# A change to a kernel

A Trainium2 kernel in Tile. Each change is traced through the code before it is run; then its result is given, and at the end why.

## The inputs

From the reference program:

~~~python
kernel_name = 'mk_adj_preln_d4_adj_64_70db6f'
~~~

The reference program's inputs, by name, type and shape:

~~~text
x: float32 [4096, 64]
adj: float32 [4096, 4096]
L0_gnn_intent_embeds: float32 [4096, 32]
L0_gnn_W_sp: float32 [6, 64, 32]
L0_gnn_a_sp: float32 [6, 64]
L0_gnn_W_int: float32 [2, 64, 32]
L0_gnn_a_int: float32 [2, 64]
L0_gnn_W_out: float32 [256, 64]
L0_gnn_a_out: float32 [128]
L1_gnn_r: float32 [1]
L1_gnn_w_att: float32 [128, 1]
L1_gnn_b_att: float32 [1]
L2_gnn_W: float32 [128, 64]
L2_gnn_b: float32 [64]
L3_gnn_weight: float32 [64, 64]
L3_gnn_bias: float32 [64]
~~~

## The kernel

This version passes the check below. Parts that the changes do not touch are left out, as marked.

~~~python
import math
from itertools import zip_longest
from contextlib import ExitStack, contextmanager
import concourse.bass as bass
import concourse.tile as tile
from concourse import bass_isa, mybir
from concourse.masks import make_identity
from concourse._compat import with_exitstack
F32 = mybir.dt.float32
BF16 = mybir.dt.bfloat16
F16 = mybir.dt.float16
F8 = mybir.dt.float8e4
# ... lines 13 to 19 left out
PSUM = bass.MemoryType.PSUM
DRAM = bass.MemoryType.DRAM
RMAX = bass_isa.ReduceOp.max
P = 128
N = 4096
NB = N // P
D = 64
G = 512
NG = N // G
GB = G // P
# ... lines 30 to 34 left out
MIN_NORM = 1e-15
PROJ_EPS = 0.004
CLIP = 1.0 - 1e-7
# ... lines 38 to 54 left out
NS = HW // G
# ... lines 56 to 89 left out
):
# ... lines 91 to 97 left out
    HO = NH * O
    D1 = D + 1
    cpool = ctx.enter_context(tc.tile_pool(name="const", bufs=1))
    npool = ctx.enter_context(tc.tile_pool(name="nodes", bufs=1))
    spool = ctx.enter_context(tc.tile_pool(name="small", bufs=2))
# ... lines 103 to 113 left out
    one_t = const(1.0, "one_t")
# ... lines 115 to 130 left out
    def layernorm_relu():
        with tc.tile_pool(name="ln", bufs=1) as wide:
# ... lines 133 to 142 left out
        nc.scalar.activation(var, var, AF.Sqrt, bias=eps_t, scale=1.0 / D)
# ... lines 144 to 147 left out
        ps = pool.tile([P, G], F32, name="tr", tag="misc")
# ... lines 149 to 152 left out
        ps = pool.tile([P, G], F32, name="row", tag="misc")
# ... lines 154 to 163 left out
        ps = ps_pool.tile([P, GB, width], F32, name="sumsT", tag="misc")
# ... lines 165 to 217 left out
        nc.scalar.activation(dst, t, AF.Exp, scale=1.0 - ALPHA)
    with ExitStack() as l0:
# ... lines 220 to 240 left out
        with ExitStack() as ha:
            hp = ha.enter_context(tc.tile_pool(name="heads", bufs=1))
            work = ha.enter_context(tc.tile_pool(name="hwork", bufs=2))
            ps_acc = ha.enter_context(tc.tile_pool(name="ps_acc", bufs=6, space=PSUM))
# ... lines 245 to 324 left out
            for g in range(NG):
# ... lines 326 to 355 left out
                for b in range(GB):
                    pt = ps.tile([P, NH // 2, P], F32, name="pairsT", tag="misc")
# ... lines 358 to 393 left out
        with ExitStack() as oa:
            hp = oa.enter_context(tc.tile_pool(name="outatt", bufs=1))
            work = oa.enter_context(tc.tile_pool(name="owork", bufs=2))
            ps_acc = oa.enter_context(tc.tile_pool(name="ps_oacc", bufs=2, space=PSUM))
# ... lines 398 to 427 left out
    with ExitStack() as l1:
        lp = l1.enter_context(tc.tile_pool(name="l1", bufs=1))
        wide = l1.enter_context(tc.tile_pool(name="l1wide", bufs=2))
        work = l1.enter_context(tc.tile_pool(name="l1work", bufs=3))
        ps_acc = l1.enter_context(tc.tile_pool(name="ps_vacc", bufs=2, space=PSUM))
        ps_dist = l1.enter_context(tc.tile_pool(name="ps_dist", bufs=2, space=PSUM))
        ps = l1.enter_context(tc.tile_pool(name="ps_l1", bufs=2, space=PSUM))
        KA = D + 2
        def scalar_tile(name):
            return lp.tile([P, 1], F32, name=name)
        rt, rabs, sqc, cc = (scalar_tile(n) for n in ("rt", "rabs", "sqc", "cc"))
# ... lines 439 to 473 left out
        pc = lp.tile([P, NB], F32, name="pc")
        nc.vector.tensor_scalar(pc, a, cneg, 1.0, ALU.mult, ALU.add)
        pm = lp.tile([P, NB], F32, name="pm")
        nc.vector.tensor_scalar(pm, pc, MIN_NORM, None, ALU.max)
        zn = norm_of(a, "zn")
        nc.vector.tensor_scalar(zn, zn, sqc, None, ALU.mult)
        zr = small("zr")
        nc.vector.reciprocal(zr, zn)
        nc.vector.tensor_scalar(zn, zn, CLIP, None, ALU.min)
        la, lb = small("la"), small("lb")
        nc.scalar.activation(la, zn, AF.Ln, bias=one_t, scale=1.0)
# ... lines 485 to 489 left out
        nrb = dot(h, wab[:, 1:2, :].to_broadcast([P, NB, D]), "nrb")
# ... lines 491 to 499 left out
        for dst, scale, fill in (
            (XA, 1.0, lambda t: (nc.vector.memset(t[:, :, D], 1.0),
                                 nc.vector.tensor_copy(t[:, :, D + 1], a))),
            (LDn, m2c, lambda t: (nc.vector.memset(t[:, :, D], 1.0),
                                  nc.vector.tensor_scalar(t[:, :, D + 1], a, c2, None, ALU.mult))),
            (LDs, -2.0, lambda t: (nc.vector.tensor_copy(t[:, :, D], a),
                                   nc.vector.memset(t[:, :, D + 1], 1.0))),
        ):
            aug = wide.tile([P, NB, KA], F32, name="aug", tag="wide")
# ... lines 509 to 616 left out
    with ExitStack() as l2:
        lp = l2.enter_context(tc.tile_pool(name="l2", bufs=1))
        work = l2.enter_context(tc.tile_pool(name="l2work", bufs=2))
        ps_acc = l2.enter_context(tc.tile_pool(name="ps_nacc", bufs=2, space=PSUM))
        ps = l2.enter_context(tc.tile_pool(name="ps_l2", bufs=3, space=PSUM))
# ... lines 622 to 669 left out
    with ExitStack() as l3:
        lp = l3.enter_context(tc.tile_pool(name="l3", bufs=1))
        work = l3.enter_context(tc.tile_pool(name="l3work", bufs=3))
        ps_acc = l3.enter_context(tc.tile_pool(name="ps_sacc", bufs=2, space=PSUM))
        ps = l3.enter_context(tc.tile_pool(name="ps_l3", bufs=2, space=PSUM))
# ... lines 675 to 689 left out
        after = lp.tile([P, P], BF16, name="after")
# ... lines 691 to 707 left out
        for g in range(NG):
            acc = ps_acc.tile([D, G], F32, name="sacc", tag="sacc")
            later = None
            for q in reversed(range(NQ)):
# ... lines 712 to 714 left out
                for t in reversed(range(JT)):
# ... lines 716 to 722 left out
                    if j > 0:
                        now = work.tile([P, G], BF16, name="later", tag="later")
# ... lines 725 to 774 left out
):
# ... lines 776 to 782 left out
    HO = NH * O
# ... lines 784 to 788 left out
    npool = ctx.enter_context(tc.tile_pool(name="nodes", bufs=1))
    spool = ctx.enter_context(tc.tile_pool(name="small", bufs=2))
# ... lines 791 to 804 left out
    one_t = const(1.0, "one_t")
# ... lines 806 to 812 left out
        for bs in halves:
# ... lines 814 to 827 left out
    def in_order():
# ... lines 829 to 832 left out
        last = {}
# ... lines 834 to 865 left out
    def inverse_root(name, v, pool):
        y, t = (pool.tile([P, v.shape[1]], F32, name=n, tag=n) for n in (name, name + "t"))
        nc.vector.tensor_scalar(
            y.bitcast(I32), v.bitcast(I32), -0.5, ROOT_BITS, ALU.mult, ALU.add
        )
        for _ in range(3):
            nc.gpsimd.tensor_tensor(t, y, y, ALU.mult)
            nc.gpsimd.tensor_tensor(t, t, v, ALU.mult)
            nc.gpsimd.tensor_scalar(t, t, -0.5, 1.5, ALU.mult, ALU.add)
            nc.gpsimd.tensor_tensor(y, y, t, ALU.mult)
        return y
    def norm_steps(bs, wide, tag, act=True, beside=(False,)):
        nb = bs.stop - bs.start
        hb = h[:, bs]
        mean = small("ln_mean", NB // 2)[:, 0:nb]
        nc.vector.tensor_reduce(mean, x[:, bs], AX.X, ALU.add)
        yield False
        nc.vector.tensor_scalar(mean, mean, 1.0 / D, None, ALU.mult)
        nc.vector.tensor_tensor(hb, x[:, bs], over(mean, D), ALU.subtract)
        yield False
        sq = wide.tile([P, nb, D], F32, name="ln_sq", tag=tag)
        if act:
            nc.scalar.activation(sq, hb, AF.Square)
        else:
            nc.vector.tensor_tensor(sq, hb, hb, ALU.mult)
        yield act
        var = small("ln_var", NB // 2)[:, 0:nb]
        nc.vector.tensor_reduce(var, sq, AX.X, ALU.add)
        if beside[0]:
            nc.gpsimd.tensor_scalar(var, var, 1.0 / D, LN_EPS, ALU.mult, ALU.add)
            yield True
            var = inverse_root("ln_root", var, wide)
            yield True
            yield True
        else:
            nc.scalar.activation(var, var, AF.Sqrt, bias=eps_t, scale=1.0 / D)
            yield True
            nc.vector.reciprocal(var, var)
        nc.vector.scalar_tensor_tensor(hb, hb, 0.0, over(var, D), ALU.max, ALU.mult)
        yield False
    def layernorm_relu(pool=None, tag="wide"):
        with ExitStack() as ln:
            wide = pool or ln.enter_context(tc.tile_pool(name="ln", bufs=2))
# ... lines 909 to 912 left out
        ps = pool.tile([P, G], F32, name="tr", tag="misc")
# ... lines 914 to 917 left out
        ps = pool.tile([P, G], F32, name="row", tag="misc")
# ... lines 919 to 928 left out
        ps = ps_pool.tile([P, GB, width], F32, name="sumsT", tag="misc")
# ... lines 930 to 942 left out
    with ExitStack() as l0:
# ... lines 944 to 1028 left out
        def transfers_after(src, *pairs):
            ins = nc.gpsimd.tensor_copy(tick.bitcast(src.dtype)[:, 0 : src.shape[1]], src)
# ... lines 1031 to 1156 left out
        with ExitStack() as pa:
            hp = pa.enter_context(tc.tile_pool(name="prep", bufs=1))
# ... lines 1159 to 1165 left out
            pm = ps.tile([P, HO], F32, name="pmh", tag="misc")
# ... lines 1167 to 1195 left out
            rows = spool.tile([P, 1], F32, name="rows")
# ... lines 1197 to 1202 left out
            now = value_tiles()
# ... lines 1204 to 1291 left out
        with ExitStack() as ha:
            hp = ha.enter_context(tc.tile_pool(name="heads", bufs=2))
# ... lines 1294 to 1296 left out
            ps_acc = ha.enter_context(tc.tile_pool(name="ps_acc", bufs=1, space=PSUM))
# ... lines 1298 to 1335 left out
            for hf in range(2):
# ... lines 1337 to 1345 left out
                for hd in range(NH):
                    first = hd == 0
# ... lines 1348 to 1361 left out
                    coming = iter(())
# ... lines 1363 to 1365 left out
                    if hf == 0 and hd + 1 < NH:
# ... lines 1367 to 1369 left out
                        now = value_tiles()
                        coming = value_steps(hd + 1, *now, zt, free[2])
                    elif hf == 0 or hd + 1 < NH:
                        now = value_tiles()
# ... lines 1374 to 1389 left out
                    def add_up(acc, values, moving, start, stop):
                        for k in range(NS):
                            ins = nc.tensor.matmul(
# ... lines 1393 to 1399 left out
                    def empty_rows():
# ... lines 1401 to 1403 left out
                        pf = ps.tile([P, GB, NS, NH], F32, name="pf", tag="misc")
# ... lines 1405 to 1422 left out
                    for j0 in range(0, NB, 2):
# ... lines 1424 to 1446 left out
                        def inside(of_b):
                            for i, j in enumerate(range(j0, j0 + 2)):
                                for n, (acc, y) in enumerate(parts):
                                    if (acc is accB) not in of_b:
                                        continue
                                    ins = add_up(
# ... lines 1453 to 1455 left out
                                        start=j == 0 and (n == 0 or acc is not parts[n - 1][0]),
                                        stop=j == NB - 1
                                        and (acc is not accB or n == len(parts) - 2 - spatial),
                                    )
                            return ins
# ... lines 1461 to 1463 left out
                        elif j0 == 0 and not first:
# ... lines 1465 to 1467 left out
                        for i, j in enumerate(range(j0, j0 + 2)):
                            for c in range(2):
                                cs = slice(c * O, (c + 1) * O)
# ... lines 1471 to 1485 left out
                        if first and j0 == 4:
                            dm = ps.tile([P, G], F32, name="dm", tag="misc")
                        if first and j0 >= 4:
# ... lines 1489 to 1500 left out
                        if first and j0 == NB - 6:
                            assert counted == NB
                            with behind(*done_at):
                                empty_rows()
                        if j0 == 0 and not first:
# ... lines 1506 to 1508 left out
                        if hf == 0 and first and j0 // 2 < NB // 4:
                            with behind(sums, *done_at):
# ... lines 1511 to 1517 stand in the diff
                        if j0 >= 2 and pending:
                            next(pending, None)
# ... lines 1520 to 1541 left out
                    def finish_unit(hf=hf, hd=hd, ev=ev, fme=fme):
# ... lines 1543 to 1547 left out
                        def by_block(s):
                            pt = ps.tile([P, GB, NS, O], F32, name="pt", tag="misc")
                            for b in range(GB):
                                nc.tensor.transpose(
                                    pt[:, b].rearrange("p k o -> p (k o)"),
# ... lines 1553 to 1555 left out
                            return pt
# ... lines 1557 to 1560 left out
                        pt, pt1 = by_block(0), by_block(1)
                        rd2 = work.tile([P, HB], F32, name="rd2", tag="rd2")
                        nc.vector.tensor_reduce(grouped(rd), pt[:, :, :, 0:3], AX.X, ALU.add)
                        nc.vector.tensor_reduce(grouped(rd2), pt[:, :, :, 3:6], AX.X, ALU.add)
# ... lines 1565 to 1568 left out
                        pt = by_block(2)
                        nc.vector.tensor_tensor(rd, rd, wh, ALU.mult)
                        nc.vector.tensor_tensor(rd, rd, rd2, ALU.subtract)
# ... lines 1572 to 1619 left out
                        if final:
                            extremes(1, slice(HB, NB - GB))
                        product(NS - 1)
                    pending = finish_unit()
            for _ in pending:
                pass
            with in_order():
                scores_row(1)
                extremes(2, slice(NB - GB, NB))
# ... lines 1629 to 1632 left out
        lq = ctx.enter_context(tc.tile_pool(name="l1", bufs=1))
        KX = 8
        KA = D + KX
        def scalar_tile(name):
            return lq.tile([P, 1], F32, name=name)
        rt, rabs, sqc, cc = (scalar_tile(n) for n in ("rt", "rabs", "sqc", "cc"))
# ... lines 1639 to 1642 left out
        def radii():
            nc.vector.scalar_tensor_tensor(rabs, rt, -1.0, rt, ALU.mult, ALU.max)
            nc.vector.reciprocal(sqc, rabs)
            nc.vector.tensor_tensor(cc, rt, rt, ALU.mult)
            nc.vector.reciprocal(cc, cc)
            nc.vector.tensor_tensor(c2, cc, cc, ALU.mult)
            nc.vector.tensor_scalar(m2c, cc, -2.0, None, ALU.mult)
            nc.vector.tensor_scalar(s2c, sqc, math.sqrt(2.0) * DIST_S, None, ALU.mult)
# ... lines 1651 to 1654 left out
            nc.vector.tensor_copy(ident16, ident)
# ... lines 1656 to 1662 left out
        a, pc, pm, pinv, pabs, left, nrb = (
            lq.tile([P, NB], F32, name=n) for n in ("a", "pc", "pm", "pinv", "pabs", "left", "nrb")
# ... lines 1665 to 1667 left out
        XC, XH, LC, LH = (
            t.bitcast(F16)[0:rows, i * N : (i + 1) * N]
            for t in (XA_all, LD_all)
            for i, rows in enumerate((P, KA))
        )
        C_XH, C_XL, C_XH2, C_EX, C_XH3, C_EL = 0, D, 2 * D, 3 * D, 3 * D + KX, 4 * D + KX
        ident16 = lq.tile([P, P], F16, name="ident16")
        MOV = lq.tile([P, N], BF16, name="MOV")
# ... lines 1676 to 1682 stand in the diff
            def scal(name):
                return work.tile([P, n], F32, name=name, tag=name, bufs=1)
            t = fat("hh")
            nc.scalar.activation(t, hb, AF.Square)
            ab, pcb, pib, pab = a[:, bs], pc[:, bs], pinv[:, bs], pabs[:, bs]
            nc.vector.tensor_reduce(ab, t, AX.X, ALU.add)
            yield False
# ... lines 1690 to 1715 stand in the diff
            e16 = work.tile([P, n, 2, 2], F16, name="e16", tag="e16", bufs=1)
            en = ef.rearrange("p i b -> p b i")
            nc.vector.tensor_copy(e16[:, :, :, 0], en)
            nc.vector.tensor_tensor(e16[:, :, :, 1], en, e16[:, :, :, 0], ALU.subtract)
# ... lines 1720 to 1739 stand in the diff
                    t, hb, wab[:, i : i + 1, :].to_broadcast([P, n, D]), ALU.mult
                )
                nc.vector.tensor_reduce(dst[:, bs], t, AX.X, ALU.add)
                yield False
            nc.vector.tensor_tensor(la, la, lb, ALU.subtract)
            nc.vector.scalar_tensor_tensor(la, la, 0.5, zr, ALU.mult, ALU.mult)
            nc.vector.tensor_tensor(left[:, bs], left[:, bs], la, ALU.mult)
            nc.vector.tensor_tensor(nrb[:, bs], nrb[:, bs], la, ALU.mult)
            nc.vector.tensor_scalar(nrb[:, bs], nrb[:, bs], bt, -1.0, ALU.add, ALU.mult)
# ... lines 1749 to 1753 left out
        def layer1_sides(bs, bank, aug):
            for b0 in range(bs.start, bs.stop, OB):
                sides = (XC, C_XL, P), (LC, C_XH, P), (XH, C_XH2, KA), (LH, C_XH3, KA)
                for dst, c, cols in sides:
# ... lines 1758 to 1767 stand in the diff
            tmp = lq.tile([P, n], F32, name="ptmp")
            lr_d = dram.tile([3, n * P], BF16, name="lr_d")
            nc.vector.tensor_copy(tmp, left[:, bs])
            for c in range(3):
                nc.vector.tensor_copy(p16[:, c], tmp)
# ... lines 1773 to 1779 stand in the diff
            nc.sync.dma_start(lr_d.rearrange("c (b p) -> (c b) p", b=n), rows)
            for r in range(0, 2 * O, O):
                nc.sync.dma_start(MOV[r : r + 3, bs.start * P : bs.stop * P], lr_d)
        HO2 = N // 4
        NK = HO2 // G
# ... lines 1785 to 1790 stand in the diff
            ps_acc = ob.enter_context(tc.tile_pool(name="ps_oacc", bufs=6, space=PSUM))
            ps = ob.enter_context(tc.tile_pool(name="ps_omisc", bufs=2, space=PSUM))
            vals = who[:, :, 0:D]
# ... lines 1794 to 1800 left out
            YB = hp.tile([P, NB, 2, D], F16, name="YBo")
            YC = hp.tile([P, NB, 2, D], F16, name="YCo")
# ... lines 1803 to 1806 left out
            YCn = hp.tile([P, NB // 8, 2, 2 * D], F16, name="YCn")
            negated = []
            aug = hp.tile([P, NB, C_EL + KX], F16, name="aug")
            meano = hp.tile([P, NK, 2, D], F16, name="meano")
# ... lines 1811 to 1824 left out
            for u in range(4):
                us = slice(u % 2 * HO2, (u % 2 + 1) * HO2)
# ... lines 1827 to 1832 left out
            psv = ps.tile([P, 8, D], F32, name="psv", tag="misc")
# ... lines 1834 to 1916 left out
            def finish_unit(u, evs, between=lambda: None):
# ... lines 1918 to 1960 left out
                for k, nm in enumerate(moved):
                    b0 = u * OB + k * GB
# ... lines 1963 to 1965 left out
            for u in range(4):
# ... lines 1967 to 1973 left out
                for q in range(NQ):
# ... lines 1975 to 1977 left out
                    for t in range(0, JT, 2):
# ... lines 1979 to 1992 left out
                        B2.append(B)
                        if t:
# ... lines 1995 to 2000 left out
                            if u == 1 and j0 == 2:
                                with behind(kept.ins):
                                    nc.gpsimd.memset(MOV, 0.0)
                        products = [(accB, YB[:, j0 : j0 + 2], B), (accC, YC[:, j0 : j0 + 2], C)]
                        if whole:
                            products[1] = accC, YC[:, j0 : j0 + 2], edges.bitcast(F8)
                            yn = YCn[:, j0 // 8].rearrange("p i (s d) -> p i s d", d=D)
                            products.append((accC, yn, B))
                        for acc, Y, E in products:
                            for i in range(2):
                                for k in range(NK):
                                    sums = nc.tensor.matmul(
# ... lines 2013 to 2016 left out
                                        stop=acc is accB and j0 + i == NB - 1,
                                    )
                    with behind(sums.ins):
                        for t in range(JT):
                            j = q * JT + t
                            fl = dict(start=(j == 0), stop=(j == NB - 1))
                            for k in range(NK):
                                ks = slice(k * G, (k + 1) * G)
# ... lines 2025 to 2033 left out
                                    rhs=m[:, t, ks].bitcast(F8),
                                    **fl,
# ... lines 2036 to 2049 stand in the diff
                nc.vector.tensor_copy(evD, dd)
                em = work.tile([P, G], F16, name="emo", tag="emo", bufs=1)
                nc.vector.tensor_scalar(em, evD, 0.0, None, ALU.is_equal)
                evs = [evD]
                for k in range(NK):
                    ev = work.tile([P, G], F32, name="evB", tag="evB", bufs=NK)
                    (nc.vector.tensor_copy if k else nc.scalar.copy)(ev, accB[k])
                    evs.append(ev)
                for k in range(NK):
# ... lines 2059 to 2067 left out
                    evs.append(ev)
                pending = (u, evs)
            side = lambda: ps_acc.tile([P, OB * P], F16, name="trd", tag="acc")
            asked = []
            coming = layer1_sides(slice(0, NB - OB), side, aug)
            def ask(n=1):
                for _ in range(n):
                    asked.extend(s for s in (next(coming, None),) if s)
            def bring(copy):
                copy(*asked.pop(0))
            with in_order():
                ask()
                bring(nc.scalar.copy)
                between = iter((1, 2, 1, 1, 0))
                def beside_unit():
                    n = next(between)
                    ask(n)
                    if n == 2:
                        bring(nc.vector.tensor_copy)
# ... lines 2087 to 2112 stand in the diff
        nc.vector.tensor_reduce(way[:, 0:1], pc, AX.X, ALU.max)
        nc.vector.tensor_reduce(way[:, 1:2], pc, AX.X, ALU.min)
        nc.vector.tensor_scalar(way[:, 1:2], way[:, 1:2], -1.0, None, ALU.mult)
        nc.vector.scalar_tensor_tensor(tmp, pc, -1.0, pc, ALU.mult, ALU.min)
# ... lines 2117 to 2120 left out
        nc.vector.scalar_tensor_tensor(tmp, nrb, -1.0, nrb, ALU.mult, ALU.max)
# ... lines 2122 to 2137 left out
        nc.vector.tensor_scalar(w1, w1, 0.0, None, ALU.is_gt)
        nc.vector.tensor_copy(bad[:, 4 * NB + 2 : 4 * NB + 3], w1)
    def pairs_fast(es, VT, nodes, scales):
# ... lines 2141 to 2147 stand in the diff
        for r in range(0, 2 * O, O):
            nc.gpsimd.memset(one3[r : r + 3, :], 1.0)
# ... lines 2150 to 2157 stand in the diff
        ends, beside, seen = [], [True], set()
        edges, sig, far, accs, squares = {}, {}, {}, {}, {}
        with ExitStack() as ss:
            ps_u = ss.enter_context(tc.tile_pool(name="ps_u", bufs=2, space=PSUM))
            ps_l = ss.enter_context(tc.tile_pool(name="ps_l", bufs=2, space=PSUM))
            ps_f = ss.enter_context(tc.tile_pool(name="ps_f", bufs=2, space=PSUM))
# ... lines 2164 to 2173 left out
            def score_pair(src, tgt, b0):
                if b0 == 0:
# ... lines 2176 to 2178 left out
                for b in range(b0, b0 + 2):
# ... lines 2180 to 2183 left out
                    pls.append(pl)
                for k, pl in enumerate(pls):
                    rs = slice(k * O, (k + 1) * O)
# ... lines 2187 to 2189 left out
                for k, pl in enumerate(pls):
                    j = src * GB + b0 + k
                    nc.scalar.activation(
                        sg[:, b0 + k, :], pl, AF.Sigmoid, bias=rb[:, j : j + 1], scale=1.0
                    )
            def distance(gi, gj, b):
                if b == 0:
                    far[gi, gj] = work.tile([P, GB, G], F32, name="yt", tag="yt", bufs=3)
                js = slice((gj * GB + b) * P, (gj * GB + b + 1) * P)
# ... lines 2199 to 2201 left out
                nc.scalar.activation(
# ... lines 2203 to 2205 left out
                    bias=nb_t,
                    scale=2.0 * DIST_K / (DIST_S * DIST_S),
                )
            def square(gi, gj, b0):
                sq = work.tile([P, 2, G], F32, name="sqy", tag="sqy", bufs=3)
                nc.scalar.activation(
                    sq, far[gi, gj][:, b0 : b0 + 2, :], AF.Square, bias=fsq_t, scale=1.0
# ... lines 2213 to 2220 left out
            def weigh(gi, gj):
                for b0 in range(0, GB, 2):
                    w = sig[gj, gi][:, b0 : b0 + 2, :]
                    nc.vector.scalar_tensor_tensor(
                        w, far[gi, gj][:, b0 : b0 + 2, :], F_K3, w, ALU.add, ALU.mult
                    )
            def turn(gi, gj, t0):
                F_, v = far[gi, gj], sig[gi, gj]
                for t in range(t0, t0 + 2):
                    pf = ps_f.tile([P, G], F32, name="pf", tag="pf")
                    for b in range(GB):
                        nc.tensor.transpose(
                            pf[:, b * P : (b + 1) * P], F_[:, b, t * P : (t + 1) * P], ident
                        )
                    nc.vector.scalar_tensor_tensor(
                        v[:, t, :], pf, F_K3, v[:, t, :], ALU.add, ALU.mult
                    )
            def add_up(acc, low, row, src, w, start, stop):
                cols, r, n = (slice(0, D), low, D) if row is None else (slice(D1 - 32, D1), row, 32)
                nc.tensor.matmul(
                    acc[r : r + n, :], lhsT=XQ[:, src, cols], rhs=w, start=start, stop=stop
                )
            def sums(gi, gj, t0):
                begin, end = (gi, gj) in first, (gi, gj) in final
# ... lines 2245 to 2249 left out
                if gi == gj:
                    j = gj * GB + t0
                    last = t0 + 2 == GB
                    add_up(accj, 0, None, j, w[:, t0], t0 == 0, last)
                    add_up(acci, D, None, j + 1, w[:, t0 + 1], begin and t0 == 0, end and last)
# ... lines 2255 to 2259 left out
            def last_column(gi, gj, t0):
                acci, accj, w = accs[gi], accs["j"], sig[gj, gi]
                begin, end = (gi, gj) in first, (gi, gj) in final
# ... lines 2263 to 2270 left out
                    return
                v = sig[gi, gj]
                for k in range(2):
# ... lines 2274 to 2279 stand in the diff
                    seen.add(gj)
                    nc.vector.tensor_copy(VT[:, grp(gj)], accj)
                else:
                    nc.vector.tensor_tensor(VT[:, grp(gj)], VT[:, grp(gj)], accj, ALU.add)
                if (gi, gj) in final:
                    assert gi in seen
                    acci = accs.pop(gi)
# ... lines 2287 to 2295 stand in the diff
            def check_edges(n):
                for _ in range(n):
                    if len(todo) + len(ahead) > CHECKS_2 + CHECKS_3:
                        check_rows(work, CHECKS_2 + CHECKS_3)
            def end_nodes(s, most):
                while ends and most:
                    if beside[0] and s % 2 == 0 and ends[0][1] < 2:
                        return
                    wait = next(ends[0][0], None)
                    ends[0][1] += 1
                    if wait is None:
                        ends.pop(0)
                    most = 0 if wait else most - 1
# ... lines 2309 to 2320 stand in the diff
                            score_pair(*ways(*soon)[s // 2], s % 2 * 2)
                        if s == 0 and done:
                            last_column(*done, 2)
                            bring(*done)
                        if s % 2 == 0 and now and now[0] != now[1]:
                            turn(*now, s)
                        if s % 2 and now:
                            sums(*now, s - 1)
                        if s == 2 and now:
                            last_column(*now, 0)
                        if later:
                            distance(*later, s)
                            if s % 2:
                                square(*later, s - 1)
# ... lines 2335 to 2348 stand in the diff
        V, hb, ab = VQ[:, bs, 0:D], h[:, bs], a[:, bs]
        def scal(name):
            return wide.tile([P, n], F32, name=name, tag=name)
        def fat(name):
            return wide.tile([P, n, D], F32, name=name, tag="fat")
        for g in range(bs.start // GB, bs.stop // GB):
            pt = bank()[:, 0 : GB * D1].rearrange("p (b d) -> p b d", d=D1)
            for b in range(GB):
                c = (g * GB + b) * P
                nc.tensor.matmul(
                    pt[:, b, :], lhsT=VT[:, c : c + P], rhs=fold_v, start=True, stop=True
                )
            gs = slice(g * GB, (g + 1) * GB)
            nc.vector.tensor_tensor(VQ[:, gs, :], pt, over(pabs[:, gs], D1), ALU.mult)
            yield False
        t = fat("xv")
# ... lines 2365 to 2372 left out
        t = fat("xg")
        nc.vector.tensor_tensor(t, hb, over(g, D), ALU.mult)
        yield False
        nc.vector.tensor_tensor(V, V, t, ALU.subtract)
        t = fat("vv")
# ... lines 2378 to 2380 left out
        nc.vector.tensor_tensor(xu, xu, g, ALU.subtract)
# ... lines 2382 to 2385 left out
        nc.vector.tensor_scalar(un, uu, MIN_NORM, None, ALU.max)
        if beside[0]:
            norm, un = un, inverse_root("un_root", un, wide)
# ... lines 2389 to 2393 left out
        else:
            nc.scalar.activation(un, un, AF.Sqrt)
# ... lines 2396 to 2398 left out
            nc.vector.reciprocal(un, un)
# ... lines 2400 to 2441 left out
        yield from norm_steps(bs, wide, "fat", beside=beside)
    VALH = float(1 << 12)
    VBITS = 128.0
    def layers_fast(es, wide, nodes, ends, parts, ready, VT):
        HO2 = N // 4
        NK = HO2 // G
# ... lines 2448 to 2459 left out
        ps = es.enter_context(tc.tile_pool(name="ps_l23", bufs=2, space=PSUM))
        lp = es.enter_context(tc.tile_pool(name="l2f", bufs=1))
        work = es.enter_context(tc.tile_pool(name="l2fwork", bufs=2))
# ... lines 2463 to 2468 left out
        for i, unit in enumerate((1.0 / VALH, 1.0 / (LO * VALH))):
# ... lines 2470 to 2489 left out
        ends.append(nodes(0, lambda: ps.tile([P, G], F32, name="pvt", tag="misc"), [False]))
        with in_order():
            for quarter, after in zip(ends, ends[1:] + [iter(())]):
                most = 12
                for wait in quarter:
                    for _ in range(min(1, most) if wait else 0):
# ... lines 2496 to 2533 left out
        for b0 in reversed(range(0, NB, GB)):
# ... lines 2535 to 2541 left out
        def layer2_group(b0, part, deg):
# ... lines 2543 to 2574 left out
            for wait in norm_steps(bs, work, "sq2"):
# ... lines 2576 to 2606 left out
        ps_acc = es.enter_context(tc.tile_pool(name="ps_sacc", bufs=2, space=PSUM))
# ... lines 2608 to 2747 left out
        edges, accs, last, ready = None, {}, None, None
# ... lines 2749 to 2797 left out
        def bring(u, ev):
            for k in range(NK):
                b0 = (u * NK + k) * GB
                pn = ps.tile([P, GB, D], F32, name="pn3", tag="misc")
                for b in range(GB):
                    nc.tensor.matmul(
                        pn[:, b, :],
                        lhsT=ev[:, k, b * P : (b + 1) * P],
                        rhs=fold_3,
                        start=True,
                        stop=True,
                    )
                og = work.tile([P, GB, D], F32, name="og", tag="og")
                nc.vector.tensor_tensor(og, pn, x[:, b0 : b0 + GB, :], ALU.add)
                nc.sync.dma_start(
                    out[b0 * P : (b0 + GB) * P, :].rearrange("(b p) f -> p b f", p=P), og
                )
        with in_order():
            for n in range(4 * PAIRS):
# ... lines 2817 to 2830 left out
                next(chains, None)
                if n == PAIRS:
                    later_ranks()
                if n in (2 * PAIRS, 2 * PAIRS + 2):
                    next(flags, None)
                done = add_up(*last) if last else None
                if ready:
                    bring(*ready)
                ready, last = done, (u, j0, w)
            nc.vector.tensor_reduce(bad[:, 0:1], bad, AX.X, ALU.add)
            bring(*add_up(*last))
        assert not todo and not ahead
    with ExitStack() as es:
        vp = es.enter_context(tc.tile_pool(name="vq", bufs=1))
        wide = es.enter_context(tc.tile_pool(name="finwide", bufs=2))
        VT = vp.tile([P, N], F32, name="VT")
        fold_v = vp.tile([P, D1], F32, name="fold_v")
        f, f2, kp, pf, ac2 = (
            vp.tile([P, NB], F32, name=n) for n in ("finf", "finf2", "kp", "finpf", "ac2")
        )
        def scales():
            nc.vector.tensor_copy(fold_v[:, 0:D], ident[:, 0:D])
# ... lines 2853 to 2858 stand in the diff
            nc.vector.tensor_tensor(f2, f, f, ALU.mult)
            nc.vector.tensor_tensor(pf, f, pc, ALU.mult)
            nc.vector.reciprocal(kp, pm)
            nc.vector.tensor_scalar(kp, kp, sqc, None, ALU.mult)
            nc.vector.tensor_scalar(ac2, a, c2, None, ALU.mult)
        HH, SS = (
            t.rearrange("p (b s d) -> p b s d", s=2, d=D)
            for t in (XA_all.bitcast(F16)[:, 0:N], XA_all.bitcast(F16)[:, N:])
        )
        ready = []
        def nodes(b0, bank, beside):
            bs = slice(b0, b0 + QB)
            yield from finish_steps(
                bs, XQ, VT, fold_v, pabs, f, f2, kp, pf, ac2, wide, bank, beside
            )
            hs = wide.tile([P, QB, D], F32, name="hs", tag="fat")
            nc.scalar.activation(HH[:, bs, 0, :], h[:, bs], AF.Copy, scale=VALH)
            yield True
            ready.append(
                nc.vector.scalar_tensor_tensor(
                    hs, h[:, bs], VALH, HH[:, bs, 0, :], ALU.mult, ALU.subtract
                )
            )
            nc.scalar.activation(HH[:, bs, 1, :], hs, AF.Copy, scale=LO)
        with ExitStack() as pe:
            ends = pairs_fast(pe, VT, nodes, scales)
        el.close()
        layers_fast(es, wide, nodes, ends, (HH, SS), ready, VT)
# ... lines 2887 to 2919 left out
def kernel(**inputs):
# ... lines 2921 to 2927 left out
    for name in _INS:
# ... lines 2929 to 2931 left out
        args.append(nc.dram_tensor(f"in_{name}_dram", a.shape, _mybir.dt.from_np(a.dtype), kind="ExternalInput").ap())
    for i, (shape, dtype) in enumerate(_OUTS):
        dt = _mybir.dt.from_np(_np.dtype(dtype))
        args.append(nc.dram_tensor(f"out_{i}_dram", shape, dt, kind="ExternalOutput").ap())
# ... lines 2936 to 2940 left out
~~~

## The check

Each version is built for the chip and then run in the instruction-level simulator with its race detector on. The run must end, and the outputs must be finite and agree with the reference within bounds. A version can fail by a data race, a semaphore race, a deadlock, NaN or inf, wrong values, a read of memory that it has not written, or a refusal by the build. The simulator fills memory that was never written with NaN and refuses most reads of bytes that still belong to an earlier tile. Tile gives a tile its slot at its first write; tiles of one tag take their slots in the order in which the code first writes them, while other ready work may be reordered; a deadlock over slots is found when the kernel is built.

## Change 1, to the kernel above

~~~diff
--- before.py
+++ after.py
@@ -1511,7 +1511,7 @@
                                 other_products(j0 // 2)
                         if hf == 0 and first and j0 == NB // 2:
                             load_products(zt, hd + 1)
-                        if j0 >= (NB // 2 + 4 if first else NB // 2 - 4):
+                        if j0 >= (NB - 8 if first else NB // 2 - 4):
                             with behind(*done_at):
                                 for _ in range(2 if first else 1):
                                     next(coming, None)
@@ -1676,7 +1676,7 @@
         last_log = []
         def layer1_nodes(bs, work, aug, last=False):
             n = bs.stop - bs.start
-            yield from norm_steps(bs, work, "fat")
+            yield from norm_steps(bs, work, "fat", beside=(last,))
             hb = h[:, bs]
             def fat(name):
                 return work.tile([P, n, D], F32, name=name, tag="fat")
@@ -1690,26 +1690,29 @@
             nc.vector.tensor_scalar(pcb, ab, cneg, 1.0, ALU.mult, ALU.add)
             zn, zr, la, lb = scal("zn"), scal("zr"), scal("la"), scal("lb")
             nc.vector.tensor_scalar(zn, ab, MIN_NORM, None, ALU.max)
-            nc.scalar.activation(zn, zn, AF.Sqrt)
             if last:
-                nc.scalar.preload_act_table_set("natural_log")
+                root = inverse_root("zn_root", zn, work)
+                nc.gpsimd.tensor_tensor(zn, zn, root, ALU.mult)
+            else:
+                nc.scalar.activation(zn, zn, AF.Sqrt)
             nc.vector.reciprocal(pib, pcb)
             ps2 = scal("pis2")
             nc.vector.tensor_scalar(ps2, pib, s2c, None, ALU.mult)
             t = fat("xs")
             nc.vector.tensor_tensor(t, hb, over(ps2, D), ALU.mult)
-            xh = aug[:, bs, C_XH : C_XH + D]
+            xh = aug[:, :, C_XH : C_XH + D]
             nc.scalar.copy(xh, t)
             yield False
-            nc.vector.tensor_scalar(zn, zn, sqc, None, ALU.mult)
-            nc.vector.reciprocal(zr, zn)
-            nc.vector.tensor_scalar(zn, zn, CLIP, None, ALU.min)
-            nc.scalar.activation(la, zn, AF.Ln, bias=one_t, scale=1.0)
-            nc.scalar.copy(aug[:, bs, C_XH2 : C_XH2 + D], xh)
-            last_log[:] = [nc.scalar.activation(lb, zn, AF.Ln, bias=one_t, scale=-1.0).ins]
-            if last:
-                nc.scalar.preload_act_table_set("sigmoid_and_others")
-            nc.vector.tensor_tensor(aug[:, bs, C_XL : C_XL + D], t, xh, ALU.subtract)
+            def logs():
+                nc.vector.tensor_scalar(zn, zn, sqc, None, ALU.mult)
+                nc.vector.reciprocal(zr, zn)
+                nc.vector.tensor_scalar(zn, zn, CLIP, None, ALU.min)
+                nc.scalar.activation(la, zn, AF.Ln, bias=one_t, scale=1.0)
+                last_log[:] = [nc.scalar.activation(lb, zn, AF.Ln, bias=one_t, scale=-1.0).ins]
+            if not last:
+                logs()
+            nc.scalar.copy(aug[:, :, C_XH2 : C_XH2 + D], xh)
+            nc.vector.tensor_tensor(aug[:, :, C_XL : C_XL + D], t, xh, ALU.subtract)
             ef = work.tile([P, 2, n], F32, name="ef", tag="ef", bufs=1)
             nc.vector.tensor_scalar(ef[:, 1], ps2, 8.0, None, ALU.mult)
             nc.vector.scalar_tensor_tensor(ef[:, 0], ab, 0.125, ps2, ALU.mult, ALU.mult)
@@ -1720,20 +1723,23 @@
             for i in range(2):
                 c = C_EX + 4 * i
                 nc.vector.tensor_copy(
-                    aug[:, bs, c : c + 4].rearrange("p b (k e) -> p b k e", e=2),
+                    aug[:, :, c : c + 4].rearrange("p b (k e) -> p b k e", e=2),
                     e16[:, :, i].unsqueeze(2).to_broadcast([P, n, 2, 2]),
                 )
                 c = C_EL + 4 * i
                 nc.vector.tensor_scalar(
-                    aug[:, bs, c : c + 4].rearrange("p b (k e) -> p b k e", e=2),
+                    aug[:, :, c : c + 4].rearrange("p b (k e) -> p b k e", e=2),
                     e16[:, :, 1 - i].unsqueeze(3).to_broadcast([P, n, 2, 2]),
                     -0.5,
                     None,
                     ALU.mult,
                 )
-            nc.vector.tensor_copy(aug[:, bs, C_XH3 : C_XH3 + D], xh)
+            nc.vector.tensor_copy(aug[:, :, C_XH3 : C_XH3 + D], xh)
             nc.vector.scalar_tensor_tensor(pab, pib, -1.0, pib, ALU.mult, ALU.max)
             yield False
+            if last:
+                logs()
+                yield True
             for i, dst in enumerate((left, nrb)):
                 t = fat("hw")
                 nc.vector.tensor_tensor(
@@ -1758,10 +1764,12 @@
                     pt = bank()
                     for b in range(OB):
                         nc.tensor.transpose(
-                            pt[:cols, b * P : (b + 1) * P], aug[:, b0 + b, c : c + cols], ident16
+                            pt[:cols, b * P : (b + 1) * P],
+                            aug[:, b0 - bs.start + b, c : c + cols],
+                            ident16,
                         )
                     yield dst[:, b0 * P : (b0 + OB) * P], pt[:cols]
-        def layer1_scores(bs, ps):
+        def layer1_scores(bs, bank):
             n = bs.stop - bs.start
             parts = lq.tile([P, 3, n], F32, name="parts")
             p16 = lq.tile([P, 3, n], BF16, name="p16")
@@ -1773,7 +1781,7 @@
                 if c < 2:
                     nc.vector.tensor_tensor(tmp, tmp, p16[:, c], ALU.subtract)
             nc.vector.tensor_copy(parts, p16)
-            pt = ps.tile([3 * n, P], F32, name="ppt", tag="misc")
+            pt = bank()[0 : 3 * n, 0:P]
             nc.tensor.transpose(pt, parts.rearrange("p c b -> p (c b)"), ident)
             rows = lq.tile([3 * n, P], BF16, name="prows")
             nc.vector.tensor_copy(rows, pt)
@@ -1785,6 +1793,7 @@
         OB = HO2 // P
         el = ctx.enter_context(ExitStack())
         wlast = el.enter_context(tc.tile_pool(name="wlast", bufs=2, side="right"))
+        aug_last = wlast.tile([P, OB, C_EL + KX], F16, name="aug_last", tag="aug", bufs=1)
         with ExitStack() as ob:
             hp = ob.enter_context(tc.tile_pool(name="outatt", bufs=1))
             work = ob.enter_context(tc.tile_pool(name="owork", bufs=2))
@@ -2036,14 +2045,17 @@
                                 )
                     if q == 0 and pending:
                         finish_unit(*pending)
-                        beside = layer1_nodes(slice((u - 1) * OB, u * OB), work, aug)
+                        us1 = slice((u - 1) * OB, u * OB)
+                        beside = layer1_nodes(us1, work, aug[:, us1])
                         pending = None
                     elif u:
                         for _ in range(2):
                             next(beside, None)
                 assert not u or next(beside, None) is None
                 if u == 3:
-                    layer1_scores(slice(0, NB - OB), ps)
+                    layer1_scores(
+                        slice(0, NB - OB), lambda: ps.tile([P, G], F32, name="ppt", tag="misc")
+                    )
                     with behind(*last_log):
                         nc.scalar.preload_act_table_set("sigmoid_and_others")
                 evD = work.tile([P, G], F32, name="evD", tag="evD", bufs=1)
@@ -2087,26 +2099,23 @@
                     elif n == 1:
                         bring(nc.scalar.copy)
                 finish_unit(*pending, beside_unit)
-                nc.scalar.preload_act_table_set("sqrt_and_others")
-                ask(3)
-                bring(nc.scalar.copy)
-                chain = layer1_nodes(slice(NB - OB, NB), wlast, aug, True)
-                for copy in (None, None, 1, 0, 1, 0, 0, None):
-                    next(chain)
-                    ask()
-                    if copy is not None:
-                        bring(nc.vector.tensor_copy if copy else nc.scalar.copy)
-                rest = layer1_sides(slice(NB - OB, NB), side, aug)
-                for copy in (nc.scalar.copy, nc.vector.tensor_copy) * 2:
-                    ask()
-                    while asked:
-                        bring(nc.vector.tensor_copy)
-                    copy(*next(rest))
-                assert next(coming, None) is None
-                for _ in chain:
-                    pass
-                layer1_scores(slice(NB - OB, NB), ps)
-    nc.vector.tensor_scalar(pm, pc, MIN_NORM, None, ALU.max)
+                for k in range(7):
+                    ask(2)
+                    bring(nc.vector.tensor_copy if k % 2 else nc.scalar.copy)
+                assert not asked and next(coming, None) is None
+        def last_unit(bank, rb):
+            bs = slice(NB - OB, NB)
+            chain = layer1_nodes(bs, wlast, aug_last, True)
+            for _ in range(9):
+                yield next(chain)
+            sides = layer1_sides(bs, lambda: bank().bitcast(F16), aug_last)
+            for side in sides:
+                yield True
+                nc.vector.tensor_copy(*side)
+            yield from chain
+            layer1_scores(bs, bank)
+            yield True
+            nc.vector.tensor_scalar(rb[:, bs], nrb[:, bs], -1.0, None, ALU.mult)
     def ranges():
         way = lq.tile([P, 5], F32, name="way")
         tmp = small("wayt")
@@ -2141,7 +2150,8 @@
         fp = es.enter_context(tc.tile_pool(name="pf", bufs=1))
         one3 = fp.tile([P, P], BF16, name="one3")
         rb = fp.tile([P, NB], F32, name="rb")
-        nc.vector.tensor_scalar(rb, nrb, -1.0, None, ALU.mult)
+        seen_b = slice(0, NB - OB)
+        nc.vector.tensor_scalar(rb[:, seen_b], nrb[:, seen_b], -1.0, None, ALU.mult)
         noid = fp.tile([P, P], BF16, name="noid")
         nc.vector.tensor_scalar(noid, ident, -2.0 * LMAX - 200.0, None, ALU.mult)
         nc.gpsimd.memset(one3, 0.0)
@@ -2150,8 +2160,8 @@
         work = es.enter_context(tc.tile_pool(name="pfwork", bufs=2))
         def grp(g):
             return slice(g * G, (g + 1) * G)
-        rows = [[(0, 0)], [(1, 1)]]
-        rows += [[(gi, gj) for gj in range(gi + 1)] for gi in reversed(range(2, NG))]
+        rows = [[(0, 0)], [(1, 1)], [(2, gj) for gj in range(3)]]
+        rows += [[(gi, gj) for gj in range(gi + 1)] for gi in reversed(range(3, NG))]
         rows.append([(1, 0)])
         jobs = [job for row in rows for job in row]
         first, final = ({row[k] for row in rows} for k in (0, -1))
@@ -2274,6 +2284,8 @@
                     c = t0 + k
                     add_up(accj, 0, D + k * 32, gi * GB + c, v[:, c], t0 == 0, t0 > 0)
                     add_up(acci, 0, k * 32, gj * GB + c, w[:, c], begin and t0 == 0, end and t0 > 0)
+            def bank():
+                return ps_f.tile([P, G], F32, name="pf", tag="pf")
             def bring(gi, gj):
                 accj = accs.pop("j")
                 if gj not in seen:
@@ -2287,9 +2299,8 @@
                     for to, r in ((0, D), (D, 0)):
                         half = VT[to : to + D, grp(gi)]
                         nc.vector.tensor_tensor(half, half, acci[r : r + D], ALU.add)
-                    if gi % 2 == 0 and gi:
-                        bank = lambda: ps_f.tile([P, G], F32, name="pf", tag="pf")
-                        ends.append([nodes(gi * GB, bank, beside), 0])
+                    if gi in (3, 4, 6):
+                        ends.append([nodes(gi // 2 * 2 * GB, bank, beside), 0])
                 del far[gi, gj]
                 for way in ways(gi, gj):
                     del sig[way], edges[way]
@@ -2309,12 +2320,14 @@
             def job(n):
                 return jobs[n] if 0 <= n < len(jobs) else None
             load_edges(*jobs[0])
+            unit = last_unit(bank, rb)
             with in_order():
                 for n in range(-2, len(jobs) + 1):
                     done, now, soon, later = (job(n + k) for k in range(-1, 3))
                     if later and n + 2 > 0:
                         load_edges(*later)
                     if n == 3:
+                        assert next(unit, None) is None
                         scales()
                     for s in range(4):
                         if soon and s // 2 < len(ways(*soon)):
@@ -2335,14 +2348,14 @@
                         busy = bool(ends)
                         beside[0] = n < len(jobs) - 1
                         if now:
-                            end_nodes(s, 4 if not soon else 1 + s % 2 * (now[0] < 4) if s else 0)
+                            end_nodes(s, 4 if not soon else 1 + (2 < n and now[0] < 4) if s else 0)
+                        next(unit, None)
                         if s == 1 and soon:
                             factor(*soon)
-                        if n > 1 and soon and s % 2 == 0:
+                        if n > 2 and soon and s % 2 == 0:
                             check_edges(1 if busy else 2 if s or now[0] == now[1] else 1)
                         if s == 3 and soon:
                             weigh(*soon)
-                            check_edges(4 if n < 0 else 0)
         return [e[0] for e in ends]
     def finish_steps(bs, VQ, VT, fold_v, pabs, f, f2, kp, pf, ac2, wide, bank, beside):
         n = bs.stop - bs.start
@@ -2853,6 +2866,7 @@
             nc.vector.tensor_tensor(
                 fold_v[:, D:], ident[:, D + 31 : D + 32], ident[:, P - 1 :], ALU.add
             )
+            nc.vector.tensor_scalar(pm, pc, MIN_NORM, None, ALU.max)
             nc.vector.tensor_scalar(pabs, pabs, sqc, 2.0 * F_C, ALU.mult, ALU.mult)
             nc.vector.tensor_scalar(f, pm, hrow, None, ALU.mult)
             nc.vector.tensor_tensor(f, f, pc, ALU.mult)
~~~

### Trace

1. The diff, hunk by hunk.
 - `coming` starts at `NB - 8` instead of `NB // 2 + 4` for the first head.
 - `layer1_nodes` passes `beside=(last,)` to `norm_steps`. For the last unit, Sqrt becomes `inverse_root`, the logs move into `logs()`, run later, and an extra yield is added. `aug[:, bs, ...]` becomes `aug[:, :, ...]`.
 - `layer1_sides` indexes `b0 - bs.start + b`; `layer1_scores` takes `bank`.
 - A new tile `aug_last` (tag "aug", pool `wlast`, bufs=1) appears. The early units' caller passes `aug[:, us1]`.
 - The tail in `ob` becomes a 7-trip ask/bring loop. `last_unit` is a new generator that `pairs_fast` drives.
 - `pm` moves to `scales`; `rb` is split; the row order and the `ends` condition change; `check_edges` calls change.

2. `coming` hunk. NB = 32, so the start moves from j0 = 20 to 24. Trips j0 = 24, 26, 28, 30 give 8 `next` calls under `range(2 if first else 1)`, against 12 before. The body of `value_steps` and any drain of `coming` are left out, so nothing is concluded here.

3. The slice change for early units. `layer1_nodes(us1, work, aug[:, us1])` hands over an 8-block view, and `aug[:, :, C_XH : C_XH + D]` then has shape [P, 8, 64] with n = 8. `layer1_sides(slice(0, NB - OB), side, aug)` has bs.start = 0, so `b0 - bs.start + b` equals the old index. For the last unit bs.start = 24, b0 = 24, giving index 0..7 in an `OB`-block tile. Bounds hold.

4. The 7-trip loop. Do the asks and brings balance? Sides for 24 blocks: 3 values of b0 times 4 = 12. Before the loop: 1 ask and 1 bring, then (1, 2, 1, 1, 0) asks 5 and brings 4. That leaves 6 asked, 5 brought, 1 waiting. The loop asks the remaining 6 (later asks yield None) and brings 7, totalling 12. `assert not asked and next(coming, None) is None` holds.

5. New operands. `inverse_root` runs VectorE and GpSimd on SBUF tiles only, so GpSimd's ban on PSUM is respected. `zn` is at least MIN_NORM, so the root is finite. `bank()[0 : 3 * n, 0:P]` has 24 partitions for n = 8 and 72 for n = 24. `bank().bitcast(F16)` turns 512 fp32 into 1024 fp16, matching 8·128 columns and one 2 KiB bank; each transpose writes an even, contiguous run, as the Trainium skill's PSUM page requires for 2-byte transposes. `aug_last` takes 8·272·2 = 4352 bytes per partition; the total cannot be formed from the printed lines.

6. Who writes `aug_last` before `layer1_sides` reads it? Constants: `C_XH, C_XL, C_XH2, C_EX, C_XH3, C_EL = 0, D, 2 * D, 3 * D, 3 * D + KX, 4 * D + KX` = 0, 64, 128, 192, 200, 264. Writers: `nc.scalar.copy(xh, t)` fills 0..63 and comes before a `yield False`. After that yield come the copy into `C_XH2`, the subtract into `C_XL`, the C_EX and C_EL loops and the `C_XH3` copy, then `yield False`. So whether sides see full data depends on how many times `chain` has been advanced.

7. Counting yields of `chain` with last=True. In `norm_steps` with `beside[0]` True: after the mean reduce (1), after the subtract (2), `yield act` (3), after the gpsimd scale (4), after `inverse_root` (5), again (6), after `scalar_tensor_tensor` (7). In `layer1_nodes`: after the `ab` reduce (8), after `nc.scalar.copy(xh, t)` (9), after `pab` (10), after `logs()` (11), then two in the left/nrb loop (12, 13). `norm_steps` is printed whole, and the body up to yield 10 is covered by the printed lines and the diff.

8. Cross-check against the passing code. There the path without `beside` gives 1, 2, 3, 4 (Sqrt), 5 (scalar_tensor_tensor), 6 (`ab`), 7 (`xh`), 8 (`pab`). The removed tuple `(None, None, 1, 0, 1, 0, 0, None)` has 8 entries, so it stopped exactly at the yield after `pab`, with every `aug` column written. The `beside` path adds two yields, so the equivalent point is the tenth.

9. Now `last_unit`: `for _ in range(9): yield next(chain)`. The ninth `next` stops at yield 9, just after the `xh` copy. The next resumption makes `sides` and enters `for side in sides`. Its first element is `(XC, C_XL, P)`: transposes reading `aug[:, b, 64:192]` for b = 0..7. Those columns are `C_XL` and `C_XH2`, whose writes sit in the segment between yields 9 and 10. That segment is reached only at `yield from chain`, after all four sides. The other sides also read them: `(LC, C_XH, P)` reads 0..127, half unwritten; `(XH, C_XH2, KA)` reads 128..199; `(LH, C_XH3, KA)` reads 200..271.

10. Could anything close this? Dependencies follow the order in which the code issues accesses: a later write to `aug_last` becomes a write after the read, so reordering cannot supply the data. Is there another writer under that name? `aug_last` is a new tile with a single use, in `last_unit`. The old `aug` in `hp` is separate storage. No memset of it is printed. The slot is claimed by the `xh` write, which covers only columns 0..63 of each block. The question stays open to the failure: columns 64..271 have no writer before the first transpose.

11. Remaining places. Drive count: 9 + 4 side yields + 4 remaining chain yields + 1 after the scores = 18, barring a yield in the left-out tail; n = -2..2 gives 20 calls, so the `assert next(unit, None) is None` at n = 3 is met. Jobs 0..4 use groups 0..2; job 5 is (7, 0), whose distance is issued at n = 3, after the unit's writes. `pm` is written in `scales()` before `f` and `kp` use it.

12. Forecast. The order fault in step 9 is certain on every schedule: TensorE transposes `aug_last` columns that nothing has written. The first failure is expected to be a read of unwritten bytes; if those bytes were only NaN fill and not refused, NaN would travel into XC, LC, XH and LH, which is the second choice.

Verdict before the run: it reads memory that it has not written, or goes out of bounds (chance of passing: 4 in 100).

### Result

The version produced NaN or inf.

~~~text
NonfiniteError: pf_18934 has 903 nan elements, 0.688934326171875%
~~~

## Trying a fix

Step 9 found it. 903 at 0.688934326171875% means 131072 elements, a `pf` bank as 128 by 1024 fp16. Only some are NaN, likely because `aug_last` covers bytes used earlier. `for _ in range(9)` must reach the tenth yield, after all columns are written.

~~~diff
--- before.py
+++ after.py
@@ -2107,5 +2107,5 @@
             bs = slice(NB - OB, NB)
             chain = layer1_nodes(bs, wlast, aug_last, True)
-            for _ in range(9):
+            for _ in range(10):
                 yield next(chain)
             sides = layer1_sides(bs, lambda: bank().bitcast(F16), aug_last)
~~~

The tenth resumption issues every write up to the `C_XH3` copy, so all four transposes follow their data. One yield moves from `yield from chain` to the loop, so the total and the assert at n = 3 stay as built. Sides now open at calls 11 to 14 and the last is copied at 15, before the first `turn` at call 17 wants `pf` banks. The main risk is a value fault in left-out lines that the NaN hid. Chance of passing: 90 in 100.

The patched version passed the check.

The run confirms the order: no NaN is left and the other checks pass; the patched version was not run on a chip. It does not confirm which earlier bytes the bank showed, a guess that the try marks as likely. The patch cures the fault and keeps the change whole. The four sides start one call later, and the segment that ends at the tenth yield is issued at call 10 instead of call 14. The other hunks, passed together, are not proven singly.

## Why change 1 failed

The rule is that a tile's reader must stand after the writers of all the bytes it reads in program order. It follows from how Tile orders accesses: a writer that the code issues later is placed behind the read, so no wait can supply the data. Before the change, eight `next(chain)` calls matched the branch without `beside`. On a chip nothing would supply those columns either, so the sides would be wrong.

The trace in hindsight. Steps 6 to 9 decided it: they count the yields on the new branch and place the missing writes after the stopping point. The counts of steps 4, 7 and 8 hold, and so does the 18 against 20 calls of step 11, apart from a possible yield in the left-out tail, which that step marks.

Step 12 put first "a read of unwritten bytes"; the run reported NaN, its second choice. Two smaller slips change nothing. In step 9, `(LH, C_XH3, KA)` does not read `C_XL` or `C_XH2`; its columns are `C_XH3` and `C_EL`, also unwritten. In step 10, `aug_last` has two uses in `last_unit`, not one.

The pass of the patched version, which differs only in that count, shows that step 2's later start of `coming` and step 5's unformed space total did not fail the check.

To carry over. When a generator is advanced a fixed number of times before its buffer is read, recount the yields on the newly taken branch, and check that the last write of every column read lies before the stopping yield.
